# A change to a kernel

A Trainium2 kernel in raw Bass. Each change is traced through the code before it is run; then its result is given, and at the end why.

## The inputs

From the reference program:

~~~python
kernel_name = 'mk_prb_d2_jaxref_r4_d24a75'
~~~

The reference program's inputs, by name, type and shape:

~~~text
L0_attn_x: float32 [2, 2048, 256]
L0_attn_Wq: float32 [256, 256]
L0_attn_bq: float32 [256]
L0_attn_Wk: float32 [256, 256]
L0_attn_bk: float32 [256]
L0_attn_Wv: float32 [256, 256]
L0_attn_bv: float32 [256]
L0_attn_gamma: float32 [256]
L0_attn_beta: float32 [256]
L0_ffn_Wr: float32 [256, 8]
L0_ffn_br: float32 [8]
L0_ffn_W1: float32 [8, 256, 256]
L0_ffn_b1: float32 [8, 256]
L0_ffn_W2: float32 [8, 256, 256]
L0_ffn_b2: float32 [8, 256]
L1_attn_w_qkv: float32 [256, 768]
L1_attn_w_proj: float32 [256, 256]
L1_ffn_router_weight: float32 [16, 256]
L1_ffn_e_bias: float32 [16]
L1_ffn_gate_w: float32 [16, 128, 256]
L1_ffn_up_w: float32 [16, 128, 256]
L1_ffn_down_w: float32 [16, 256, 128]
L1_ffn_sh_gate_w: float32 [256, 256]
L1_ffn_sh_up_w: float32 [256, 256]
L1_ffn_sh_down_w: float32 [256, 256]
~~~

## The kernel

This version passes the check below. Parts that the changes do not touch are left out, as marked.

~~~python
from contextlib import ExitStack
import concourse.bass as bass
from concourse import mybir
P = 128
ALU = mybir.AluOpType
ACT = mybir.ActivationFunctionType
AX = mybir.AxisListType
F32 = mybir.dt.float32
BF16 = mybir.dt.bfloat16
I32 = mybir.dt.int32
U32 = mybir.dt.uint32
class Steps:
    def __init__(self, eng, sem, base=0):
        self.eng, self.sem, self.base, self.n = eng, sem, base, 0
# ... lines 15 to 24 left out
    def __init__(self, eng, sem, lanes, base=0):
        self.eng, self.sem, self.base, self.n = eng, sem, base, 0
# ... lines 27 to 35 left out
def staggered(eng, count, depth, stages, turn=2):
# ... lines 37 to 42 left out
def wait(eng, sem, value):
    if not (isinstance(value, int) and value <= 0):
        eng.wait_ge(sem, value)
# ... lines 46 to 50 left out
    for l, (acc, src, out) in each:
        lanes(l, tt, acc, src[:, :, 0:16], src[:, :, 16:32], ALU.add)
    for i in range(2, parts[0][1].shape[2] // 16):
        for l, (acc, src, out) in each:
            lanes(l, tt, acc, acc, src[:, :, 16 * i:16 * i + 16], ALU.add)
    for l, (acc, src, out) in each:
        lanes(l, tt, acc[:, :, 0:4], acc[:, :, 0:4], acc[:, :, 4:8], ALU.add)
    for l, (acc, src, out) in each:
        lanes(l, tt, acc[:, :, 8:12], acc[:, :, 8:12], acc[:, :, 12:16], ALU.add)
    for l, (acc, src, out) in each:
        lanes(l, tt, acc[:, :, 0:4], acc[:, :, 0:4], acc[:, :, 8:12], ALU.add)
    for l, (acc, src, out) in each:
        lanes(l, tt, acc[:, :, 4:6], acc[:, :, 0:4:2], acc[:, :, 1:4:2], ALU.add)
    for l, (acc, src, out) in each:
        lanes(l, tt, out, acc[:, :, 4], acc[:, :, 5], ALU.add)
    for l, _ in each:
# ... lines 67 to 81 left out
    for l, _, _, _ in each:
        lanes.join(l)
def exact_root(nc, step, a, y, w):
    tt, ts, stt = nc.vector.tensor_tensor, nc.vector.tensor_scalar, nc.vector.scalar_tensor_tensor
    r, q, hi, lo, p, e, d = w
# ... lines 87 to 103 left out
def first_weights(nc, w, beta, C, E, ctx):
# ... lines 105 to 111 left out
    w_in = nc.alloc_semaphore(name="b_w_in")
    def load(eng):
        eng.dma_start(wr[:], w["Wr"].rearrange("(k p) e -> p k e", p=P)).then_inc(w_in, 16)
        eng.dma_start(br[:], w["br"].unsqueeze(0)).then_inc(w_in, 16)
        for dst, name in ((wq, "Wq"), (wk, "Wk"), (wv, "Wv")):
            eng.dma_start(dst[:], w[name].rearrange("(k p) n -> p k n", p=P)).then_inc(w_in, 16)
        for dst, name in ((bq, "bq"), (bk, "bk")):
# ... lines 119 to 121 left out
        eng.dma_start(bt[:], beta.unsqueeze(0).to_broadcast([P, C])).then_inc(w_in, 16)
    return (wq, wk, wv, bq, bk, bv, bt, wr, br, w_in), load
def norm_and_project(nc, x_dram, xn_dram, mask_dram, kbias_dram, w, shared, load_ahead, qs_dram, ks_dram, vs_dram, ffn_dram, B, T, C, HEADS,
                     HV, ctx):
    sb = lambda name, shape, dt=F32: ctx.enter_context(nc.sbuf_tensor(name, shape, dt))
    ps = lambda name, shape, dt=F32: ctx.enter_context(nc.psum_tensor(name, shape, dt))
    sem = lambda name: nc.alloc_semaphore(name=name)
    K = C // P
    TT = 4
    CH = TT * P
    NT = B * T // P
    HT = NT // B
    N = B * T // CH
    NB = N // B
    D = C // HEADS
    E = w["Wr"].shape[1]
    SLOTS = 2
    NQ = vs_dram.shape[0] // B
    HQ = HEADS // NQ
# ... lines 141 to 143 left out
    c_ = sb("ln_c", [P, NT, C])
    hi = sb("ln_hi", [P, 4, C])
    lo = sb("ln_lo", [P, 4, C])
    q0 = sb("ln_q0", [P, 4, C])
# ... lines 148 to 166 left out
    parts = sb("b_parts", [P, 4, 3, CH], BF16)
# ... lines 168 to 189 left out
    parts_out = [sem(f"b_parts_out{i}") for i in range(4)]
# ... lines 191 to 199 left out
    with nc.Block() as block:
        @block.sync
        def _(sp):
# ... lines 203 to 209 left out
            def load_experts(b):
                sp.wait_ge(idx_ok, b + 1)
                for s in range(SLOTS):
                    e = sp.value_load(idx[0:1, b, s:s + 1], min_val=0, max_val=E - 1)
                    n = b * SLOTS + s
                    sp.dma_start(w1[:, n], w["W1"][bass.ds(e, 1)].rearrange("o (k p) n -> p (o k) n", p=P)).then_inc(exp_in[b], 16)
                    sp.dma_start(b1[:, n], w["b1"][bass.ds(e, 1)].rearrange("o (k p) -> p (o k)", p=P),
                                 allow_slow_non_contiguous=True).then_inc(exp_in[b], 16)
                    sp.dma_start(w2[:, n], w["W2"][bass.ds(e, 1)].rearrange("o (k p) n -> p (o k) n", p=P)).then_inc(exp_in[b], 16)
                    sp.dma_start(b2[:, n], w["b2"][bass.ds(e, 1)].to_broadcast([P, C])).then_inc(exp_in[b], 16)
            def store(c):
                b, u = divmod(c, NB)
                for i in range(4):
                    sp.wait_ge(parts_ok, c * 4 + (i + 1))
# ... lines 224 to 236 stand in the diff
                                 va[:, :, q * HQ:(q + 1) * HQ, :]).then_inc(va_out, 16)
                sp.wait_ge(fo_ok, c * 2 + 2)
                sp.dma_start(ffn_t[:, chunk(c)], fo[:, c % 2]).then_inc(fo_out[c % 2], 16)
            store_normed(0)
            for c in range(N):
                if c % NB == 0:
                    load_experts(c // NB)
# ... lines 244 to 249 left out
            HB = kbias_dram.shape[0] // B
            for b in range(B):
                dst = kbias_dram[b * HB:(b + 1) * HB].rearrange("h (t p) -> t h p", p=P)
                sp.dma_start(dst, kb[b * HT:(b + 1) * HT].unsqueeze(1).to_broadcast([HT, HB, P])).then_inc(stored, 16)
# ... lines 254 to 260 stand in the diff
        def _(pool):
            nc.gpsimd.memset(ident[:], 0.0).then_inc(ident_a, 1)
            pool.wait_ge(ident_a, 1)
            nc.gpsimd.affine_select(out=ident[:], in_=ident[:], compare_op=ALU.not_equal, fill=1.0, base=0,
# ... lines 265 to 267 left out
            nc.gpsimd.memset(va[:, :, :, D:D + 1], 1.0).then_inc(va_set, 1)
            def low(t0):
                for t in (t0, t0 + 1):
                    pool.wait_ge(nhi_ok, t + 1)
                    nc.gpsimd.tensor_tensor(lo[:, t % 4, :], q0[:, t % 4, :], hi[:, t % 4, :], ALU.subtract).then_inc(nlo_ok, 1)
            def last_part(c):
                for i in range(4):
                    pool.wait_ge(mid_ok, c * 4 + (i + 1))
                    nc.gpsimd.tensor_tensor(parts[:, i, 2, :], r[:, i, :], parts[:, i, 1, :], ALU.subtract).then_inc(parts_ok, 1)
# ... lines 277 to 285 left out
        def _(pe):
            pe.wait_ge(ident_ok, 1)
            def turn(n):
# ... lines 289 to 358 left out
        def _(act):
            def centre(b):
                act.wait_ge(mean_ok, b + 1)
                for t in range(b * HT, b * HT + HT):
                    nc.scalar.activation(c_[:, t, :], x[:, t, :], ACT.Identity, bias=st[:, NM, t:t + 1], scale=1.0).then_inc(centred, 1)
# ... lines 364 to 366 left out
            def quotient(t0):
                for t in (t0, t0 + 1):
                    act.wait_ge(root_ok, t // HT + 1)
                    wait(act, xn_ok, t - 3)
                    nc.scalar.activation(q0[:, t % 4, :], c_[:, t, :], ACT.Copy, scale=st[:, REC, t:t + 1]).then_inc(quot_ok, 1)
# ... lines 372 to 375 left out
            def take(c):
                for i in range(4):
                    act.wait_ge(pq_ok, c * 8 + (i + 1))
                    wait(act, r_ok, (c - 1) * 4 + i + 1 if c else 0)
                    bias = (bqs, bk)[i // 2][:, i % 2:i % 2 + 1]
# ... lines 381 to 387 stand in the diff
                act.wait_ge(exp_in[b], 16 * 4 * SLOTS)
                for i in range(4):
                    act.wait_ge(pq_ok, c * 8 + (4 + i + 1))
# ... lines 391 to 394 left out
                    nc.scalar.copy(parts[:, i, 1, :], r[:, i, :]).then_inc(mid_ok, 1)
# ... lines 396 to 425 left out
        def _(dve):
# ... lines 427 to 438 left out
            def variances(b):
                of = [slice(i * HT // 2, (i + 1) * HT // 2) for i in range(2)]
# ... lines 441 to 453 left out
            def quotient(t0):
# ... lines 455 to 470 left out
                for i, t, b in pair:
                    lanes.join(i)
                    stt(x[:, t, :], pr[:, i, :], st[:, REC, t:t + 1], q0[:, b, :], ALU.mult, ALU.add).then_inc(xn_ok, 1)
# ... lines 474 to 481 left out
            def split(c):
                for i in range(4):
                    dve.wait_ge(hi_ok, c * 4 + (i + 1))
                    wait(dve, parts_ok, (c - 1) * 4 + i + 1 if c else 0)
                    tt(r[:, i, :], qf[:, i, :], parts[:, i, 0, :], ALU.subtract).then_inc(r_ok, 1)
            def biased(c):
                wait(dve, va_ok, c * 2)
                for i in range(2):
                    dve.wait_ge(pv_ok, c * 4 + (i + 1))
                    tt(vb[:, i], pv[:, i], bv[:].unsqueeze(1).to_broadcast([P, 2, C]), ALU.add).then_inc(vb_ok, 1)
            def output(c):
# ... lines 493 to 499 left out
                for i in range(2):
                    dve.wait_ge(pv_ok, c * 4 + (2 + i + 1))
                    stt(fo[:, c % 2, 2 * i:2 * i + 2, :], pv[:, i], 0.5,
                        b2h[:, b:b + 1, :].to_broadcast([P, 2, C]), ALU.mult, ALU.add).then_inc(fo_ok, 1)
# ... lines 504 to 538 left out
def attention(nc, qs_dram, ks_dram, vs_dram, kbias_dram, mask_dram, att_dram, slots_dram, x_dram, xn_dram, ffn_dram, gamma, x1_dram,
              ahead_a, ahead_r, B, T, C, HEADS, HV, ctx):
    sb = lambda name, shape, dt=F32: ctx.enter_context(nc.sbuf_tensor(name, shape, dt))
    ps = lambda name, shape, dt=F32: ctx.enter_context(nc.psum_tensor(name, shape, dt))
    sem = lambda name: nc.alloc_semaphore(name=name)
    D = C // HEADS
    HQ = 4
    NQ = B * HEADS // HQ
# ... lines 547 to 560 stand in the diff
    for qb in range(NB):
        d = 4 * qb
        for kt in range(d):
            groups.append((qb, [(kt, 0, 512, 0)]))
        groups.append((qb, [(d, 0, 512, 0)]))
        groups.append((qb, [(d + 1, 128, 384, 0), (d + 3, 384, 128, 384)]))
        groups.append((qb, [(d + 2, 256, 256, 0)]))
    NG, N1 = len(groups), len(first)
    ends = [i for i, f in enumerate(first) if f[2] + f[3] == (f[1] + 1) * P]
    last = [max(g for g in range(NG) if groups[g][0] == qb) for qb in range(NB)]
# ... lines 571 to 577 left out
    def plan():
        steps, done, spent, passed, chain_, waiting = [], 0, 0.0, 0.0, [], []
        def chain_step():
            if chain_:
                k, m, qb = chain_.pop(0)
                steps.append(("max", m, qb, k))
                if k == 5:
                    waiting.append((len(steps), m, qb))
        def first_steps(due):
            nonlocal done, spent
            while done < NQ * N1 and spent + cost1[done % N1] / sum(cost1) / 2 <= due:
                m, i = divmod(done, N1)
                steps.append(("first", m, i, 0))
                spent += cost1[i] / sum(cost1)
                done += 1
                chain_step()
                if i in done_at:
                    chain_.extend((k, m, done_at.index(i)) for k in range(6))
                    chain_step()
        for j in range(NQ * NG + LAG + 1):
            n, g = divmod(j, NG)
            for hh in range(HQ):
                if n < NQ:
                    first_steps(passed + lead(passed))
                if waiting and (len(steps) >= waiting[0][0] + 6 or n == NQ):
                    _, m, qb = waiting.pop(0)
                    steps.append(("rows", m, qb, 0))
                if done == NQ * N1:
                    chain_step()
                if n < NQ:
                    steps.append(("score", n, g, hh))
                    passed += width[g] / sum(width) / HQ
            if LAG <= j < NQ * NG + LAG:
                vn, vg = divmod(j - LAG, NG)
                steps.append(("values", vn, vg, 0))
                if vg in last:
                    steps.append(("take", vn, last.index(vg), 0))
            if j >= LAG + 1:
                tn, tg = divmod(j - LAG - 1, NG)
                if tg in last:
                    steps.append(("turn", tn, last.index(tg), 0))
# ... lines 619 to 624 stand in the diff
    prob = sb("c_prob", [P, NP, HQ, QB])
    osb = sb("c_osb", [P, QB])
    idf = sb("c_idf", [P, P])
    idb = sb("c_idb", [P, P], BF16)
    negk = sb("c_negk", [P, P], BF16)
    cut = sb("c_cut", [P, W1])
    spare = sb("c_spare", [P, 2, W1])
    mx = sb("c_mx", [P, HQ, KT, T // W1])
    nm = sb("c_nm", [P, HQ, KT])
    nr = sb("c_nr", [P, HQ, KT])
    msp = sb("c_msp", [P, HQ, 3, 4], BF16)
    mT = sb("c_mT", [12 * HQ, P], BF16)
    maskq = sb("c_maskq", [P, NQ, KT])
    rec = sb("c_rec", [P, 4, HQ])
    att = sb("c_att", [P, 2, KT, HQ * D])
    G = sb("c_gamma", [P, C])
    TT, NCH, NQB = 4, KT // 4, NQ // B
    part = sb("c_part", [P, NQB, TT, C // NQB])
    ff = sb("c_ff", [P, TT, C])
    stats = sb("c_stats", [P, KT, 6])
    mean, diff, var, root, one, scale = (sb(f"c_{n}", [P, KT]) for n in ("mean", "diff", "var", "root", "one", "scale"))
# ... lines 646 to 660 stand in the diff
    first_ok = sem("c_first_ok")
    max_ok = sem("c_max_ok")
    split_ok = sem("c_split_ok")
    mturn_ok = sem("c_mturn_ok")
    mtake_ok = sem("c_mtake_ok")
# ... lines 666 to 668 left out
    att_ok = sem("c_att_ok")
    chain = sem("c_chain")
    chain2 = sem("c_chain2")
    att_out = [sem(f"c_att_out{i}") for i in range(2)]
    spare_ok = sem("c_spare_ok")
    NZ, XW = 24, slots_dram.shape[1]
    NSLOT = slots_dram.shape[0] // P
# ... lines 676 to 699 stand in the diff
            for n in range(NQ):
                b = n * HQ // HEADS
                sp.dma_start(maskq[:, n], mask_dram[:, b * KT:(b + 1) * KT]).then_inc(mask_in, 16)
            for kind, n, a, hh in steps:
                if kind == "rows":
                    rows(n, a)
                    if n == 0 and a == 0:
                        load(1, 1)
                elif kind == "values" and a == NG - 1 and n + 2 < NQ:
# ... lines 709 to 715 left out
        def _(pool):
            nc.gpsimd.memset(idf[:], 0.0)
            nc.gpsimd.memset(idb[:], 0.0)
            nc.gpsimd.memset(cut[:], 0.0)
            nc.gpsimd.memset(negk[:], 0.0).then_inc(const_p, 1)
            pool.wait_ge(const_p, 1)
            for t in (idf, idb):
                nc.gpsimd.affine_select(out=t[:], in_=t[:], compare_op=ALU.not_equal, fill=1.0, base=0,
                                        pattern=[[-1, P]], channel_multiplier=1)
            nc.gpsimd.affine_select(out=cut[:, W1 - P:], in_=cut[:, W1 - P:], compare_op=ALU.is_ge, fill=NEG, base=0,
                                    pattern=[[-1, P]], channel_multiplier=1)
            nc.gpsimd.affine_select(out=negk[:], in_=negk[:], compare_op=ALU.is_ge, fill=NEG, base=0,
# ... lines 728 to 735 stand in the diff
                if g:
                    pool.wait_ge(filled, 16 * g)
                nc.gpsimd.iota(zero[:].bitcast(I32)[:, :, C:C + 1], pattern=[[P, NZ], [1, 1]], base=B * T * TOP_K + g * NZ * P,
                               channel_multiplier=1).then_inc(zero_ok, 1)
                pool.wait_ge(zero_ok, g + 2)
                pool.dma_start(slots_dram.rearrange("(n p) c -> p n c", p=P)[:, g * NZ:(g + 1) * NZ, :], zero[:]).then_inc(filled, 16)
            def sum_ahead(c):
                tiles = slice(c * TT, (c + 1) * TT)
                rows = lambda a: a.rearrange("(n p) c -> p n c", p=P)[:, tiles, :]
                pool.dma_start(ahead_a[:, c], rows(xn_dram)).then_inc(ahead_in, 16)
                pool.dma_start(ahead_r[:, c], rows(x_dram)).then_inc(ahead_in, 16)
                wait(pool, sum_ok, 2 * c)
                pool.dma_start(ff[:], rows(ffn_dram)).then_inc(part_in, 16)
                for q in range(NQB):
                    pool.dma_start(part[:, q], att_dram[:, q, tiles, :]).then_inc(part_in, 16)
# ... lines 751 to 753 left out
                nc.gpsimd.tensor_tensor(a, a, part[:], ALU.add).then_inc(sum_ok, 1)
# ... lines 755 to 757 left out
            for n in range(NQ):
# ... lines 759 to 761 left out
                pool.wait_ge(att_ok, n * NB + NB)
# ... lines 763 to 767 left out
                        sum_ahead(c)
            for i in range(2):
                pool.wait_ge(att_out[i], 16 * NQ // 2)
            pool.wait_ge(filled, 16 * (NSLOT // NZ))
# ... lines 772 to 803 stand in the diff
                    mm.then_inc(score_ok, 1)
                elif kind == "values":
                    qb, pieces = groups[a]
                    if a == 0:
                        pe.wait_ge(v_in[s], n // 2 * 16 + 16)
                    if a == 0 or groups[a - 1][0] != qb:
                        wait(pe, take_ok, n * NB + qb)
                    pe.wait_ge(exp_ok, (n * NG + a + 1) * HQ)
                    for kt, q0, qn, at in pieces:
                        for h in range(HQ):
                            mm = nc.tensor.matmul(po[HV * h:HV * h + HV, q0:q0 + qn], vh[:, s, kt, h, :],
                                                  prob[:, a % NP, h, at:at + qn], start=(kt == 0),
                                                  stop=(a in last and kt == pieces[-1][0]),
                                                  tile_position=(0, HV * h))
# ... lines 818 to 829 stand in the diff
                if kind != "score":
                    continue
                u = (n * NG + g) * HQ + hh
                w = sum(p[2] for p in groups[g][1])
                act.wait_ge(score_ok, u + 1)
                if hh == 0:
                    wait(act, values_ok, n * NG + g - (NP - 1))
                nc.scalar.activation(prob[:, g % NP, hh, 0:w], pst[:, u % NS, 0:w], ACT.Exp).then_inc(exp_ok, 1)
        @block.vector
# ... lines 839 to 845 stand in the diff
            step_a = Steps(dve, ahead_chain)
            def ahead_statistics(src, i):
                for t in (2 * i, 2 * i + 1):
                    ins = nc.vector.bn_stats(stats[:, t, :], src[:, t, :])
                if i == KT // 2 - 1:
                    step_a(ins)
# ... lines 852 to 869 left out
            def ahead_normalise(src, i):
                for t in (2 * i, 2 * i + 1):
                    ins = ts(A_[:, t, :], src[:, t, :], mean[:, t:t + 1], scale[:, t:t + 1], ALU.subtract, ALU.mult)
# ... lines 873 to 882 left out
            H = KT // 2
            def ahead(i):
# ... lines 885 to 894 left out
                elif i < 3 * H + 2:
                    ahead_residual(*divmod(i - 2 * H - 2, 2))
                elif i < 4 * H + 2:
                    ahead_statistics(R_, i - 3 * H - 2)
                elif i == 4 * H + 2:
                    ahead_variance(1e-5)
                elif i == 4 * H + 3:
                    ahead_scale()
# ... lines 903 to 926 stand in the diff
                        dve.wait_ge(max_ok, n * N1 + done_at[a] + 1)
                        nc.vector.tensor_reduce(nm[:, :, of], mx[:, :, of, :], AX.X, ALU.max).then_inc(chain, 1)
                    else:
                        dve.wait_ge(chain, base + hh)
                    if hh == 1:
                        nc.vector.tensor_scalar(nm[:, :, of], nm[:, :, of], 0.0, -1.0, ALU.max, ALU.mult).then_inc(chain, 1)
                    elif hh == 2:
                        nc.vector.tensor_copy(msp[:, :, 0, :], nm[:, :, of]).then_inc(chain, 1)
                    elif hh == 3:
                        tt(nr[:, :, of], nm[:, :, of], msp[:, :, 0, :], ALU.subtract).then_inc(chain, 1)
                    elif hh == 4:
                        nc.vector.tensor_copy(msp[:, :, 1, :], nr[:, :, of]).then_inc(chain, 1)
                    elif hh == 5:
                        tt(msp[:, :, 2, :], nr[:, :, of], msp[:, :, 1, :], ALU.subtract).then_inc(split_ok, 1)
# ... lines 941 to 947 stand in the diff
                    nc.vector.tensor_copy(osb[:], po[:]).then_inc(take_ok, 1)
                elif kind == "turn":
                    if n == 0 and a == 0:
# ... lines 951 to 957 stand in the diff
                    if a == 0 and n >= 2:
                        dve.wait_ge(att_out[n % 2], 16 * (n // 2))
                    dst = att[:, n % 2, a * 4:a * 4 + 4, :].rearrange("p t (h d) -> p t h d", d=D)
                    tt(dst, o[:, :, :, 0:D], rec[:].unsqueeze(3).to_broadcast([P, 4, HQ, D]), ALU.mult).then_inc(att_ok, 1)
            for i in range(slices, 5 * H + 4):
                ahead(i)
def join_and_project(nc, x_dram, xn_dram, att_dram, ffn_dram, gamma, x1_dram, rows_dram, turned_dram, wqkv, router_w, ahead, QT, KT,
                     V1, QL, KL, prob, spare, B, T, C, M, ctx):
    sb = lambda name, shape, dt=F32: ctx.enter_context(nc.sbuf_tensor(name, shape, dt))
    ps = lambda name, shape, dt=F32: ctx.enter_context(nc.psum_tensor(name, shape, dt))
    sem = lambda name: nc.alloc_semaphore(name=name)
    K, TT = C // P, 4
    CH = TT * P
    NCH = T // CH
    NQ = 4
# ... lines 973 to 977 left out
    at = sb("d_at", [P, 2, NQ, TT, C // NQ])
# ... lines 979 to 983 left out
    NR, E = prob.shape[1], prob.shape[2]
# ... lines 985 to 999 left out
    rest_in = [sem(f"d_rest_in{i}") for i in range(2)]
# ... lines 1001 to 1011 left out
    N = B * NCH
# ... lines 1013 to 1019 left out
    with nc.Block() as block:
        @block.sync
        def _(sp):
            def load_attention(m):
# ... lines 1024 to 1026 left out
                for q in range(NQ):
                    sp.dma_start(at[:, s, q], att_dram[:, NQ + q, m * TT:(m + 1) * TT, :]).then_inc(in_ok[s], 16)
            def load_rest(m):
                s, n = m % 2, NCH + m
                wait(sp, x1_ok, m - 1)
                sp.dma_start(x[:, s], place(x_dram, n)).then_inc(rest_in[s], 16)
                sp.dma_start(ff[:, s], place(ffn_dram, n)).then_inc(rest_in[s], 16)
# ... lines 1034 to 1039 left out
            sp.dma_start(G[:], gamma.unsqueeze(0).to_broadcast([P, C])).then_inc(w_in, 16)
# ... lines 1041 to 1052 left out
        def _(act):
# ... lines 1054 to 1058 left out
            def normalise(i, src, dst, done):
                def body(m):
# ... lines 1061 to 1065 left out
                    for t in range(TT):
                        ins = nc.scalar.activation(dst[:, s, t, :], src[:, s, t, :], ACT.Identity, bias=nb[:, i, s, t:t + 1],
# ... lines 1068 to 1087 left out
            def take_values(n):
                b, u = divmod(n, NCH)
                for i in range(2):
                    act.wait_ge(pv_ok, n * 2 + (i + 1))
                    dst = V1[:, b, :, u * TT + 2 * i:u * TT + 2 * i + 2, :].rearrange("p q t e -> p t q e")
# ... lines 1093 to 1107 left out
        def _(pe):
            pe.wait_ge(id_ok, 1)
            def turn(n):
                wait(pe, xs_ok, n)
                if n < NCH:
                    src = ahead[:, n]
                else:
                    pe.wait_ge(y1_ok, n - NCH + 1)
                    src = y1[:, n % 2]
# ... lines 1117 to 1156 left out
        def _(dve):
            tt, ts = nc.vector.tensor_tensor, nc.vector.tensor_scalar
            def steps(i, m, per_chunk):
                return Steps(dve, chain[i], m * per_chunk)
            def statistics(step, src, i, s, eps):
                for t in range(TT):
                    ins = nc.vector.bn_stats(stats[:, i, t, :], src[:, t, :])
# ... lines 1164 to 1183 left out
            def attended(m):
# ... lines 1185 to 1188 left out
                ins = tt(o[:, s].rearrange("p t (q e) -> p q t e", q=NQ), at[:, s],
# ... lines 1190 to 1220 left out
            for i in range(2 * K):
                dst = (QL, KL)[i // K][:].rearrange("p (b k) m -> p k b m", k=K)[:, i % K]
# ... lines 1223 to 1225 left out
def landmarks_and_kernel3(nc, QL, KL, KS, KTb, Vb, VTb, qbd, KT, V1, tbd, e_bias, comb, rank, picked, ends, place, share, GR, TOPG, TOPK, SCALE, T, M, D, NPR, ctx):
    sb = lambda name, shape, dt=F32: ctx.enter_context(nc.sbuf_tensor(name, shape, dt))
    ps = lambda name, shape, dt=F32: ctx.enter_context(nc.psum_tensor(name, shape, dt))
    sem = lambda name: nc.alloc_semaphore(name=name)
    NT = T // P
    HT = T // 2
# ... lines 1232 to 1248 left out
    s3_ok, mx_ok, ex_ok, tr_ok, ta_ok, u_ok, uc_ok, w_ok, rs_ok, ts_ok, o_ok, mh_ok = (
        sem(f"t_{n}") for n in ("s3_ok", "mx_ok", "ex_ok", "tr_ok", "ta_ok", "u_ok", "uc_ok", "w_ok",
                                "rs_ok", "ts_ok", "o_ok", "mh_ok"))
    NR, E = comb.shape[1], comb.shape[2]
# ... lines 1253 to 1267 left out
    by = sb("r_by", [P, NR, E])
# ... lines 1269 to 1271 left out
    BM = QL.shape[1]
# ... lines 1273 to 1275 left out
    qs = sb("l_qs", [P, BM, M])
# ... lines 1277 to 1279 left out
    mx, sm, cm = (sb(f"l_{n}", [P, NPR]) for n in ("mx", "sm", "cm"))
    l_chain, hm_ok, ones_ok, ks_ok, q_ok, s2_ok, d_ok, e_ok = (
        sem(f"l_{n}") for n in ("chain", "hm_ok", "ones_ok", "ks_ok", "q_ok", "s2_ok", "d_ok", "e_ok"))
# ... lines 1283 to 1285 left out
    HALF = NPR // 2
# ... lines 1287 to 1597 left out
def inverse(nc, KTb, Vb, VTb, tbd, W, comb, rank, ends, place, share, owner, rows_dram, xrows, slots_dram, early, TOPK, NPR, ITERS,
            ctx):
    sb = lambda name, shape, dt=F32: ctx.enter_context(nc.sbuf_tensor(name, shape, dt))
    ps = lambda name, shape, dt=F32: ctx.enter_context(nc.psum_tensor(name, shape, dt))
    sem = lambda name: nc.alloc_semaphore(name=name)
    NG, M = NPR // 4, VTb.shape[2]
    two = [slice(h * M, (h + 1) * M) for h in range(2)]
    At, X = (sb(f"i_{n}", [P, NPR, M]) for n in ("At", "X"))
# ... lines 1606 to 1608 left out
    NR, E = comb.shape[1], comb.shape[2]
    NT = owner.shape[1]
    C = xrows.shape[2] - 16
# ... lines 1612 to 1614 left out
    by = sb("r_by2", [P, NR, E])
    before = sb("r_before", [1, NT, E])
# ... lines 1617 to 1619 left out
    pm = ps("i_pm", [P, 2 * NG, 4 * P])
# ... lines 1621 to 1739 left out
def kernel1(nc, QT, KS, W, wproj, x1_dram, load_ahead, place, share, xrows, slots_dram, early, B, T, C, M, D, ctx):
    sb = lambda name, shape, dt=F32: ctx.enter_context(nc.sbuf_tensor(name, shape, dt))
    ps = lambda name, shape, dt=F32: ctx.enter_context(nc.psum_tensor(name, shape, dt))
    sem = lambda name: nc.alloc_semaphore(name=name)
# ... lines 1744 to 1746 left out
    NT = T // P
    N, DEPTH = B * NT, 8
# ... lines 1749 to 1756 left out
    mx, sm, rs = (sb(f"k_{n}", [P, 2, H]) for n in ("mx", "sm", "rs"))
# ... lines 1758 to 1763 left out
    id0, id_ok, hm_ok, w_in, kbd_ok, chain_p, max_ok, sum_ok = (
        sem(f"k_{n}") for n in ("id0", "id_ok", "hm_ok", "w_in", "kbd_ok", "chain_p", "max_ok", "sum_ok"))
    tag_ok, sent = sem("k_tag_ok"), sem("k_sent")
    TOPK, NR = place.shape[1], place.shape[2]
# ... lines 1768 to 1770 left out
    at = lambda a, n, u, s: a.rearrange("(n p) c -> n p c", p=P)[bass.ds(u + s * NT, 1)][0]
    with nc.Block() as block:
# ... lines 1773 to 1807 left out
        def _(pe):
# ... lines 1809 to 1821 left out
            def turn(n, u, s):
# ... lines 1823 to 1859 left out
        def _(dve):
            dve.wait_ge(hm_ok, 1)
            for bk in range(B * K):
                ins = nc.vector.tensor_tensor(kbd[:, bk], KS[:, bk:bk + 1, :].to_broadcast([P, H8, M]), over(hm[:], M), ALU.mult)
# ... lines 1864 to 1883 left out
def expert_weights(nc, gw, uw, dw, sgw, suw, sdw, C, I, E, NSH, ctx):
# ... lines 1885 to 1887 left out
    w_in = nc.alloc_semaphore(name="x_w_in")
    def load(eng):
        for e0, n, gs, us, ds in ((0, E, gw, uw, dw), (E, NSH, sgw, suw, sdw)):
# ... lines 1891 to 1895 left out
def experts(nc, turned_dram, gu, d, w_in, owner, y4_space, x2, slots_dram, parts_dram, out_dram, N, C, I, E, NSH,
            TOPK, ctx):
    sb = lambda name, shape, dt=F32: ctx.enter_context(nc.sbuf_tensor(name, shape, dt))
    sem = lambda name: nc.alloc_semaphore(name=name)
    K, CH, TT = C // P, 512, 4
    NCH, NR = N // CH, N // P
    NS = owner.shape[1]
# ... lines 1903 to 1919 left out
    ps = ctx.enter_context(nc.psum_tensor("x_ps", [P, 8, CH], F32))
    pg = ps[:, 0:4].rearrange("p (s i) n -> p s i n", i=2)
    py = ps[:, 4:8].rearrange("p (s b) (t c) -> p s (b t) c", s=2, c=C)
# ... lines 1923 to 1938 left out
    NQ = NCH * NSH
    with nc.Block() as block:
        @block.sync
        def _(sp):
# ... lines 1943 to 1951 left out
            for c in range(NCH):
                src = parts_dram[0:N * TOPK].rearrange("(n p k) c -> p n (k c)", p=P, k=TOPK)
# ... lines 1954 to 2069 left out
        def _(dve):
            tt = nc.vector.tensor_tensor
            for n in range(1, NU + 3):
# ... lines 2073 to 2085 left out
                if 0 <= m < NU:
# ... lines 2087 to 2090 left out
                    tt(yr[:, m % YB], pyr[:, m % 2], tags[:, 2 * m:2 * m + 2, 1:2].to_broadcast([P, 2, C]), ALU.mult).then_inc(yr_ok, 1)
# ... lines 2092 to 2098 left out
            def add_routed(c, ranks):
                s = c % 2
                of = lambda k: y4[:, s, :, k * C:(k + 1) * C]
# ... lines 2102 to 2107 left out
            def add_residual(c):
                b, u = divmod(c * TT, x2.shape[2] // P)
                mine = x2[:, b * K:(b + 1) * K, u * P:(u + TT) * P].rearrange("p k (t n) -> p t k n", n=P)
                part = acc[:, c % 2].rearrange("p t (k n) -> p t k n", n=P)
# ... lines 2112 to 2126 left out
def two_layers(nc, x, Wq, bq, Wk, bk, Wv, bv, gamma, beta, Wr, br, W1, b1, W2, b2, w_qkv, w_proj, router_wT, e_bias,
               gate_w, up_w, down_w, sh_gate_w, sh_up_w, sh_down_w, out):
    B, T, C = x.shape
    N = B * T
    HEADS, HV = 16, 32
    DA = C // HEADS
    NQ = B * HEADS // 4
    NPR = B * HEADS // 2
    M, ITERS = 64, 6
    E, GROUPS, TOP_GROUPS, TOP_K, SCALE = 16, 4, 2, 4, 2.5
    I = gate_w.shape[2]
    NSH = sh_gate_w.shape[1]
    flat = lambda a: a.rearrange("b t c -> (b t) c")
    dram = lambda name, shape, dt=F32: nc.dram_tensor(name, shape, dt).ap()
# ... lines 2141 to 2148 stand in the diff
    x1 = dram("s_x1", [N, C])
    XW = C + 16
    NSLOT = -(-(N * TOP_K + E * (P - 1)) // P // 8) * 8
    rows_dram = dram("s_rows", [N, C])
    turned = dram("s_turned", [N // 512, P, C // P, 512])
# ... lines 2154 to 2160 stand in the diff
                shared, load = first_weights(nc, w, beta, C, Wr.shape[1], first)
                with ExitStack() as c:
                    norm_and_project(nc, flat(x), xn, mask, kbias, w, shared, load, qs, ks, vs, ffn, B, T, C, HEADS, HV, c)
        QT = kept.enter_context(nc.sbuf_tensor("QT", [P, B * C // P, T], F32))
        ahead_r, ahead = (QT[:, i * C // P:(i + 1) * C // P].rearrange("p k t -> p (k t)").rearrange("p (n t c) -> p n t c", t=4, c=C)
                          for i in range(2))
        with nc.cleanup_on_exit():
            with ExitStack() as c:
                attention(nc, rows(qs), rows(ks), vs, kbias, mask, att, slots, flat(x), xn, ffn, gamma, x1, ahead, ahead_r,
                          B, T, C, HEADS, HV, c)
        with nc.cleanup_on_exit():
            with ExitStack() as layer:
                place = layer.enter_context(nc.sbuf_tensor("place", [P, TOP_K, N // P], I32))
                share = layer.enter_context(nc.sbuf_tensor("share", [P, TOP_K, N // P], F32))
                owner = layer.enter_context(nc.sbuf_tensor("owner", [1, NSLOT], I32))
                EARLY = 64
                with ExitStack() as lm:
                    sb = lambda name, shape: lm.enter_context(nc.sbuf_tensor(name, shape, F32))
                    KS = sb("KS", [P, B * C // P, M])
                    W = sb("W", [P, NPR, 32])
                    xrows = sb("x_rows", [P, N // P, XW])
                    KT = xrows[:].rearrange("p n c -> p (n c)")[:, 0:B * C // P * T].rearrange("p (a t) -> p a t", t=T)
                    with ExitStack() as k23:
                        s2 = lambda name, shape: k23.enter_context(nc.sbuf_tensor(name, shape, F32))
                        comb = s2("comb", [P, N // P, E])
                        rank = s2("r_rank", [P, 2, N // P, E])
                        ends = s2("r_ends", [P, E])
# ... lines 2188 to 2191 left out
                        with ExitStack() as kv:
                            s3 = lambda name, shape: kv.enter_context(nc.sbuf_tensor(name, shape, F32))
                            V1 = s3("V1", [P, B, NPR // B, T // P, 32])
                            QL, KL = (s3(n, [P, B * C // P, M]) for n in ("QL", "KL"))
# ... lines 2196 to 2219 left out
    C = a['L0_attn_x'].shape[2]
    I = a['L1_ffn_gate_w'].shape[1]
# ... lines 2222 to 2238 left out
~~~

## The check

Each version is built for the chip and then run in the instruction-level simulator with its race detector on. The run must end, and the outputs must be finite and agree with the reference within bounds. A version can fail by a data race, a semaphore race, a deadlock, NaN or inf, wrong values, a read of memory that it has not written, or a refusal by the build. The simulator fills memory that was never written with NaN and refuses most reads of bytes that still belong to an earlier tile.

## Change 1, to the kernel above

~~~diff
--- before.py
+++ after.py
@@ -224,13 +224,14 @@
                     dst = (qs_dram, ks_dram)[i // 2]
                     m = i % 2
                     hi, mid, lo = (parts[:, i, p:p + 1, :] for p in range(3))
-                    dst = dst[:, :, u * CH:(u + 1) * CH][b * C + m * P:b * C + m * P + P]
+                    first, second = (dst[f][b * C + m * P:b * C + m * P + P, :, u * CH:(u + 1) * CH] for f in range(2))
                     if i < 2:
-                        rows = ((0, 3, parts[:, i]), (3, 2, parts[:, i, 0:2]), (5, 1, hi))
+                        rows = ((first[:, 0:2], parts[:, i, 0:2]), (first[:, 2:3], hi), (second[:, 0:2], parts[:, i, 1:3]), (second[:, 2:3], hi))
                     else:
-                        rows = ((0, 3, hi.to_broadcast([P, 3, CH])), (3, 2, mid.to_broadcast([P, 2, CH])), (5, 1, lo))
-                    for r0, nr, src in rows:
-                        sp.dma_start(dst[:, r0:r0 + nr, :], src).then_inc(parts_out[i], 16)
+                        rows = ((first[:, 0:2], hi.to_broadcast([P, 2, CH])), (first[:, 2:3], mid), (second[:, 0:1], mid),
+                                (second[:, 1:3], parts[:, i, 0:3:2]))
+                    for to, src in rows:
+                        sp.dma_start(to, src).then_inc(parts_out[i], 16)
                 sp.wait_ge(va_ok, c * 2 + 2)
                 for q in range(NQ):
                     sp.dma_start(vs_dram[b * NQ + q][:, u * TT:(u + 1) * TT],
@@ -254,7 +255,7 @@
             sp.wait_ge(stored, 16 * (N + 1 + B))
             sp.wait_ge(va_out, 16 * NQ * N)
             for i in range(4):
-                sp.wait_ge(parts_out[i], 16 * 3 * N)
+                sp.wait_ge(parts_out[i], 16 * 4 * N)
             for i in range(2):
                 sp.wait_ge(fo_out[i], 16 * N // 2)
         @block.gpsimd
@@ -381,7 +382,7 @@
                     nc.scalar.activation(qf[:, i, :], pq[:, i % 2, :], ACT.Relu, bias=bias,
                                          scale=0.25 if i < 2 else 1.0).then_inc(qf_ok, 1)
                     act.wait_ge(qf_ok, c * 4 + (i + 1))
-                    wait(act, parts_out[i], c * 48)
+                    wait(act, parts_out[i], c * 64)
                     nc.scalar.copy(parts[:, i, 0, :], qf[:, i, :]).then_inc(hi_ok, 1)
             def hidden(c):
                 b = c // NB
@@ -547,14 +548,14 @@
     QB = 512
     NB = T // QB
     KT = T // P
-    R0, R1 = 6 * D + 1, 6 * D + 4
+    RT, RC = P // 2, P // 2 - 3 * D
     NEG = -2.0 ** 32
     BF16_ONES = 0x3F803F80
     W1 = 512
-    NF, NS = 3, 3
+    NS = 3
     first = []
     for qt in range(KT):
-        for hh in range(HQ):
+        for hh in range(0, HQ, 2):
             for i, k0 in enumerate(range(0, (qt + 1) * P, W1)):
                 first.append((hh, qt, k0, min(W1, (qt + 1) * P - k0), i))
     groups = []
@@ -619,6 +620,8 @@
         assert done == NQ * N1 and not waiting and not chain_
         return steps
     steps = plan()
+    uses = [(kind, n * {"first": N1, "rows": NB, "turn": NB}[kind] + a + 1)
+            for kind, n, a, hh in steps if kind in ("first", "rows", "turn")]
     qa = sb("c_qa", [P, 2, HQ, T], BF16)
     ka = sb("c_ka", [P, 2, HQ, T], BF16)
     vh = sb("c_vh", [P, 2, KT, HQ, HV])
@@ -646,15 +649,16 @@
     g_in, part_in, ahead_in, sum_ok = sem("c_g_in"), sem("c_part_in"), sem("c_ahead_in"), sem("c_sum_ok")
     ahead_chain, x1_ok, x1_out = sem("c_ahead_chain"), sem("c_x1_ok"), sem("c_x1_out")
     A_, R_ = (a.rearrange("p c t e -> p (c t) e") for a in (ahead_a, ahead_r))
-    pf = ps("c_pf", [P, NF, W1])
+    pf = ps("c_pf", [P, 2, 2, W1])
     pst = ps("c_pst", [P, NS, QB])
     po = ps("c_po", [P, QB])
-    pm = ps("c_pm", [P, QB])
-    qk_in = [[sem(f"c_qk_in{i}_{h}") for h in range(HQ)] for i in range(2)]
+    main_in = [[sem(f"c_main_in{i}_{h}") for h in range(HQ)] for i in range(2)]
+    rest_in = [sem(f"c_rest_in{i}") for i in range(2)]
     v_in = [sem(f"c_v_in{i}") for i in range(2)]
     mask_in = sem("c_mask_in")
     const_p = sem("c_const_p")
-    ones_ok, mx_ok = [sem(f"c_ones_ok{i}") for i in range(2)], sem("c_mx_ok")
+    main_ok, rest_ok = ([sem(f"c_{n}_ok{i}") for i in range(2)] for n in ("main", "rest"))
+    mx_ok = sem("c_mx_ok")
     score_ok = sem("c_score_ok")
     exp_ok = sem("c_exp_ok")
     values_ok = sem("c_values_ok")
@@ -676,24 +680,34 @@
     TOP_K = 4
     zero = sb("c_zero", [P, NZ, XW])
     zero_ok, filled = sem("c_zero_ok"), sem("c_filled")
-    pmb = pm[:].bitcast(BF16)
+    main_at = [RT * (hh % 2) for hh in range(HQ)]
+    rest_at = [RT - r for r in main_at]
+    EVEN, ODD = slice(0, HQ, 2), slice(1, HQ, 2)
+    words = lambda a, r0, s, heads: a[r0:r0 + RC, s, heads, :].bitcast(U32)
     with nc.Block() as block:
         @block.sync
         def _(sp):
             def load(m, s):
+                of = lambda a, f, hh: a[f][(m * HQ + hh) * 3 * D:(m * HQ + hh + 1) * 3 * D]
                 for hh in range(HQ):
-                    h = m * HQ + hh
-                    sp.dma_start(qa[0:6 * D, s, hh, :], qs_dram[bass.ds(h * (6 * D), 6 * D)]).then_inc(qk_in[s][hh], 16)
-                    sp.dma_start(ka[0:6 * D, s, hh, :], ks_dram[bass.ds(h * (6 * D), 6 * D)]).then_inc(qk_in[s][hh], 16)
-                    if hh == 0:
-                        sp.wait_ge(ones_ok[s], 2)
-                    sp.dma_start(ka[6 * D:6 * D + 1, s, hh, :],
-                                 kbias_dram[bass.ds(m * HQ + hh, 1)]).then_inc(qk_in[s][hh], 16)
+                    r = slice(main_at[hh] + RC, main_at[hh] + RT)
+                    sp.dma_start(qa[r, s, hh, :], of(qs_dram, 0, hh)).then_inc(main_in[s][hh], 16)
+                    sp.dma_start(ka[r, s, hh, :], of(ks_dram, 0, hh)).then_inc(main_in[s][hh], 16)
+                sp.wait_ge(main_ok[s], 4)
+                for hh in range(HQ):
+                    sp.dma_start(ka[main_at[hh]:main_at[hh] + 1, s, hh, :],
+                                 kbias_dram[m * HQ + hh:m * HQ + hh + 1]).then_inc(main_in[s][hh], 16)
+                for hh in range(HQ):
+                    r = slice(rest_at[hh] + RC, rest_at[hh] + RT)
+                    sp.dma_start(qa[r, s, hh, :], of(qs_dram, 1, hh)).then_inc(rest_in[s], 16)
+                    sp.dma_start(ka[r, s, hh, :], of(ks_dram, 1, hh)).then_inc(rest_in[s], 16)
                 sp.dma_start(vh[:, s], vs_dram[bass.ds(m, 1)][0]).then_inc(v_in[s], 16)
             def rows(m, qb):
                 sp.wait_ge(mtake_ok, m * NB + qb + 1)
+                if m < 2 and qb == 0:
+                    sp.wait_ge(rest_ok[m], 4)
                 for hh in range(HQ):
-                    sp.dma_start(qa[R0:R1, m % 2, hh, qb * QB:(qb + 1) * QB].rearrange("c (t n) -> c t n", n=P),
+                    sp.dma_start(qa[rest_at[hh]:rest_at[hh] + 3, m % 2, hh, qb * QB:(qb + 1) * QB].rearrange("c (t n) -> c t n", n=P),
                                  mT[12 * hh:12 * hh + 12, :]).then_inc(rows_in, 16)
             load(0, 0)
             sp.dma_start(G[:], gamma.unsqueeze(0).to_broadcast([P, C])).then_inc(g_in, 16)
@@ -728,8 +742,11 @@
                                     pattern=[[1, P]], channel_multiplier=-1).then_inc(const_p, 1)
             pool.wait_ge(const_p, 2)
             for s in range(2):
-                nc.gpsimd.memset(ka[6 * D:, s].rearrange("p b t -> p (b t)").bitcast(U32), BF16_ONES).then_inc(ones_ok[s], 1)
-            pool.wait_ge(ones_ok[1], 2)
+                nc.gpsimd.memset(words(ka, 0, s, EVEN), 0).then_inc(main_ok[s], 1)
+                nc.gpsimd.memset(words(ka, RT, s, ODD), 0).then_inc(main_ok[s], 1)
+                nc.gpsimd.memset(words(ka, RT, s, EVEN), BF16_ONES).then_inc(rest_ok[s], 1)
+                nc.gpsimd.memset(words(ka, 0, s, ODD), BF16_ONES).then_inc(rest_ok[s], 1)
+            pool.wait_ge(rest_ok[1], 2)
             nc.gpsimd.memset(zero[:], 0.0).then_inc(zero_ok, 1)
             pool.wait_ge(zero_ok, 1)
             def fill(g):
@@ -772,32 +789,49 @@
         @block.tensor
         def _(pe):
             pe.wait_ge(const_p, 2)
-            turns = rows = 0
+            used = 0
+            def free_slot():
+                nonlocal used
+                if used >= 2:
+                    kind, count = uses[used - 2]
+                    if kind == "first":
+                        pe.wait_ge(max_ok, count)
+                    elif kind == "rows":
+                        pe.wait_ge(mtake_ok, count)
+                    else:
+                        pe.wait_ge(att_ok, count)
+                used += 1
+                return (used - 1) % 2
             for kind, n, a, hh in steps:
                 s = n % 2
                 if kind == "first":
                     fh, qt, k0, kn, _ = first[a]
-                    i = n * N1 + a
                     if qt == 0:
-                        pe.wait_ge(qk_in[s][fh], n // 2 * 48 + 48)
-                    wait(pe, max_ok, i - (NF - 1))
-                    nc.tensor.matmul(pf[:, i % NF, 0:kn], qa[0:R0, s, fh, qt * P:(qt + 1) * P], ka[0:R0, s, fh, k0:k0 + kn],
-                                     start=True, stop=True).then_inc(first_ok, 1)
+                        for h in (fh, fh + 1):
+                            pe.wait_ge(main_in[s][h], n // 2 * 48 + 48)
+                    slot = free_slot()
+                    for h in (fh, fh + 1):
+                        r = slice(main_at[h], main_at[h] + RT)
+                        mm = nc.tensor.matmul(pf[:, slot, h - fh, 0:kn], qa[r, s, h, qt * P:(qt + 1) * P], ka[r, s, h, k0:k0 + kn],
+                                              start=True, stop=True, tile_position=(main_at[h], 0))
+                    mm.then_inc(first_ok, 1)
                 elif kind == "rows":
                     pe.wait_ge(split_ok, n * NB + a + 1)
-                    wait(pe, att_ok, turns)
-                    nc.tensor.transpose(pmb[0:12 * HQ, 0:P], msp[:].rearrange("p h c t -> p (h c t)"), idb[:]).then_inc(mturn_ok, 1)
-                    rows += 1
+                    slot = free_slot()
+                    nc.tensor.transpose(pf[:, slot, 0, 0:P // 2].bitcast(BF16)[0:12 * HQ], msp[:].rearrange("p h c t -> p (h c t)"),
+                                        idb[:]).then_inc(mturn_ok, 1)
                 elif kind == "score":
                     qb, pieces = groups[a]
+                    if a == 0 and hh == 0:
+                        pe.wait_ge(rest_in[s], n // 2 * 128 + 128)
                     if hh == 0 and (a == 0 or groups[a - 1][0] != qb):
                         pe.wait_ge(rows_in, (n * NB + qb + 1) * 64)
                     u = (n * NG + a) * HQ + hh
                     wait(pe, exp_ok, u - (NS - 1))
                     for kt, q0, qn, at in pieces:
                         diag = kt >= 4 * qb
-                        mm = nc.tensor.matmul(pst[:, u % NS, at:at + qn], ka[0:R1, s, hh, kt * P:(kt + 1) * P],
-                                              qa[0:R1, s, hh, qb * QB + q0:qb * QB + q0 + qn],
+                        mm = nc.tensor.matmul(pst[:, u % NS, at:at + qn], ka[:, s, hh, kt * P:(kt + 1) * P],
+                                              qa[:, s, hh, qb * QB + q0:qb * QB + q0 + qn],
                                               start=True, stop=not diag)
                         if diag:
                             mm = nc.tensor.matmul(pst[:, u % NS, at:at + P], idb[:], negk[:], start=False, stop=True)
@@ -818,12 +852,10 @@
                     mm.then_inc(values_ok, 1)
                 elif kind == "turn":
                     pe.wait_ge(take_ok, n * NB + (a + 1))
-                    wait(pe, att_ok, turns)
-                    wait(pe, mtake_ok, rows)
+                    slot = free_slot()
                     for t in range(4):
-                        mm = nc.tensor.transpose(pm[:, t * P:(t + 1) * P], osb[:, t * P:(t + 1) * P], idf[:])
+                        mm = nc.tensor.transpose(pf[:, slot, 0, t * P:(t + 1) * P], osb[:, t * P:(t + 1) * P], idf[:])
                     mm.then_inc(turn_ok, 1)
-                    turns += 1
         @block.scalar
         def _(act):
             for kind, n, g, hh in steps:
@@ -839,7 +871,10 @@
         def _(dve):
             nc.vector.memset(mx[:], 0.0).then_inc(mx_ok, 1)
             for s in range(2):
-                nc.vector.memset(qa[6 * D:, s].rearrange("p b t -> p (b t)").bitcast(U32), BF16_ONES).then_inc(ones_ok[s], 1)
+                nc.vector.memset(words(qa, 0, s, EVEN), BF16_ONES).then_inc(main_ok[s], 1)
+                nc.vector.memset(words(qa, RT, s, ODD), BF16_ONES).then_inc(main_ok[s], 1)
+                nc.vector.memset(words(qa, RT, s, EVEN), 0).then_inc(rest_ok[s], 1)
+                nc.vector.memset(words(qa, 0, s, ODD), 0).then_inc(rest_ok[s], 1)
             dve.wait_ge(mx_ok, 1)
             dve.wait_ge(const_p, 2)
             tt, ts = nc.vector.tensor_tensor, nc.vector.tensor_scalar
@@ -903,24 +938,27 @@
                 else:
                     ahead_normalise(R_, i - 4 * H - 4)
             LAST = max(j for j, s in enumerate(steps) if s[0] in ("first", "max", "rows"))
-            slices = 0
+            slices = used = 0
             for j, (kind, n, a, hh) in enumerate(steps):
                 if kind == "score" and j > LAST and hh % 2 == 0 and slices < 5 * H + 4:
                     ahead(slices)
                     slices += 1
+                if kind in ("first", "rows", "turn"):
+                    slot = used % 2
+                    used += 1
                 if kind == "first":
                     fh, qt, k0, kn, part = first[a]
-                    i = n * N1 + a
-                    dve.wait_ge(first_ok, i + 1)
+                    dve.wait_ge(first_ok, n * N1 + a + 1)
                     if k0 + kn == (qt + 1) * P:
                         e = n * len(ends) + ends.index(a)
-                        if e >= 2:
-                            dve.wait_ge(max_ok, (e - 2) // len(ends) * N1 + ends[(e - 2) % len(ends)] + 1)
-                        nc.vector.tensor_tensor_reduce(spare[:, e % 2, 0:kn], pf[:, i % NF, 0:kn], cut[:, W1 - kn:], 1.0, 0.0,
-                                                       ALU.add, ALU.max, mx[:, fh, qt, part:part + 1]).then_inc(max_ok, 1)
+                        if e >= 1:
+                            dve.wait_ge(max_ok, (e - 1) // len(ends) * N1 + ends[(e - 1) % len(ends)] + 1)
+                        for h in range(2):
+                            ins = nc.vector.tensor_tensor_reduce(spare[:, h, 0:kn], pf[:, slot, h, 0:kn], cut[:, W1 - kn:], 1.0, 0.0,
+                                                                 ALU.add, ALU.max, mx[:, fh + h, qt, part:part + 1])
+                        ins.then_inc(max_ok, 1)
                     else:
-                        nc.vector.tensor_reduce(mx[:, fh, qt, part:part + 1], pf[:, i % NF, 0:kn], AX.X,
-                                                ALU.max).then_inc(max_ok, 1)
+                        nc.vector.tensor_reduce(mx[:, fh:fh + 2, qt, part], pf[:, slot, :, 0:kn], AX.X, ALU.max).then_inc(max_ok, 1)
                 elif kind == "max":
                     of, base = slice(4 * a, 4 * a + 4), (n * NB + a) * 5
                     if hh == 0:
@@ -941,7 +979,7 @@
                 elif kind == "rows":
                     dve.wait_ge(mturn_ok, n * NB + a + 1)
                     wait(dve, rows_in, (n * NB + a) * 64)
-                    nc.vector.tensor_copy(mT[:], pmb[0:12 * HQ, 0:P]).then_inc(mtake_ok, 1)
+                    nc.vector.tensor_copy(mT[:], pf[:, slot, 0, 0:P // 2].bitcast(BF16)[0:12 * HQ]).then_inc(mtake_ok, 1)
                 elif kind == "take":
                     dve.wait_ge(values_ok, n * NG + (last[a] + 1))
                     wait(dve, turn_ok, n * NB + a)
@@ -951,7 +989,7 @@
                         dve.wait_ge(mask_in, 16 * NQ)
                     dve.wait_ge(turn_ok, n * NB + (a + 1))
                     step = Steps(dve, chain2, n * (3 * NB) + 3 * a)
-                    o = pm[:].rearrange("p (t h e) -> p t h e", t=4, h=HQ)
+                    o = pf[:, slot, 0, :].rearrange("p (t h e) -> p t h e", t=4, h=HQ)
                     step(nc.vector.tensor_scalar(rec[:], o[:, :, :, D], 1e-30, None, ALU.max))
                     step(nc.vector.reciprocal(rec[:], rec[:]))
                     step(tt(rec[:], rec[:], over(maskq[:, n, a * 4:a * 4 + 4], HQ), ALU.mult))
@@ -2141,8 +2179,8 @@
     xn = dram("s_xn", [N, C])
     mask = dram("s_mask", [P, N // P])
     kbias = dram("s_kbias", [B * HEADS, T], BF16)
-    qs = dram("s_qs", [B * C, 6, T], BF16)
-    ks = dram("s_ks", [B * C, 6, T], BF16)
+    qs = dram("s_qs", [2, B * C, 3, T], BF16)
+    ks = dram("s_ks", [2, B * C, 3, T], BF16)
     vs = dram("s_vs", [NQ, P, T // P, 4, HV])
     ffn = dram("s_ffn", [N, C])
     att = dram("s_att", [P, NQ, T // P, 4 * DA])
@@ -2154,7 +2192,7 @@
     slots = dram("s_slots", [NSLOT * P, XW])
     parts = dram("s_parts", [N * TOP_K + NSLOT * P, C])
     w = dict(Wq=Wq, Wk=Wk, Wv=Wv, bq=bq, bk=bk, bv=bv, Wr=Wr, br=br, W1=W1, b1=b1, W2=W2, b2=b2)
-    rows = lambda a: a.rearrange("c s t -> (c s) t")
+    rows = lambda a: a.rearrange("f c s t -> f (c s) t")
     with ExitStack() as kept:
         with nc.cleanup_on_exit():
             with ExitStack() as first:
~~~

### Trace

1. Hunks in order.
- `store`: `qs_dram`/`ks_dram` become two families of three rows. Four DMAs per `i` instead of three, on `parts_out[i]`.
- Final wait becomes `16 * 4 * N`, and the reuse wait becomes `c * 64`.
- Constants: RT, RC replace R0, R1; NF is dropped; `first` steps over head pairs.
- `uses` is a new list of users of the shared PSUM slots.
- PSUM: `pf` is [P,2,2,512] and `pm` goes. Semaphores: `main_in`, `rest_in`, `main_ok`, `rest_ok`.
- `load` and `rows` use new partitions of `qa`/`ka`.
- Pool and Vector memsets fill 16-row strips; Pool then waits on `rest_ok[1]`.
- PE: `free_slot`, paired matmuls with `tile_position`, transposes into `pf`, 128-row score.
- Vector: `slot`, paired reductions, `spare[:, h]`, `mT` and `o` from `pf`.
- DRAM shapes and the `rows` lambda.

2. Products. q families are (hi, mid, hi) and (mid, lo, hi). k families are (hi, hi, mid) and (mid, hi, lo), the last two from `parts[:, i, 0:3:2]`. Paired: hh, mh, hm, then mm, lh, hl. The old layout gave hh, mh, lh, hm, mm, hl, so it is the same six.

3. Counts in `store`. Both branches list four entries, so each chunk adds 64. At c=0 the wait is skipped, at c=1 it is 64, and at the end 64·N. Only completed totals are awaited, which agrees.

4. Row geometry. C=256 with 16 heads gives D=16, RT=64, RC=16. Head 0: main 0..63, rest 64..127; head 1 is swapped. DMAs fill 16..63 and 80..127; memsets fill 0..15 and 64..79. `of` takes 48 rows at `(m*HQ+hh)*48` of the flattened (c s) axis, in step with `h*D` channels of three. All 128 rows are written.

5. Constants. Main: `qa` ones, `ka` zeros with kbias on row `main_at`, so kbias is added once. Rest: `ka` ones, `qa` zeros with three split-maximum rows on `rest_at`. The 128-row score gives bias plus three parts, as before.

6. Does PE read main rows before they are filled? `sp.wait_ge(main_ok[s], 4)` counts 2 from Pool and 2 from Vector, then kbias is loaded. PE waits `n // 2 * 48 + 48` for both heads: q, k and kbias. Ordered.

7. Rest rows. `rest_in[s]` gets 4·2·16=128 per load, matching the wait. The strips reach PE through `sp.wait_ge(rest_ok[m], 4)` in `rows` for m=0,1, then `rows_in`. The three-row DMA cannot precede the zero memset.

8. PSUM sums: `pf` 4 banks, `pst` 3, `po` 1, which is 8. The two paired matmuls sit on row tiles 0 and 64. Could they collide? The PSUM page of the Trainium skill warns about different row tiles writing one bank; here `h - fh` picks different banks. The increment is on the second, and the tensor engine page says matmuls complete in program order.

9. Slot reuse. Use 0 takes slot 0, use 1 slot 1, use 2 waits for use 0. A `first` waits `max_ok` = n*N1+a+1, a `rows` waits `mtake_ok`, a `turn` waits `att_ok`; each is incremented once per step after its last read of `pf`. Vector counts `used` over the same three kinds, so slots match. Both walk `steps` in one order, so the reuse waits point only backwards.

10. `spare`. At e=0 there is no wait; at e=1 the count of `ends[0]` is awaited before both halves are rewritten. Sound. The plain reduction writes [P,2] from [P,2,kn], two banks read by one instruction, which the skill's errata notes permit.

11. Planner. Shared halves of `first` shorten the distance between chains. At a head-group border the next group's first block now has 8 entries. Step k=5 falls on entry 5 and the next k=2 (which rewrites `msp`) on entry 10, with two chain steps and scores between, so `rows` gets its six steps in time. At the start, the burst must reach k=5 plus six steps before the first score: about 19 pairs, against 27 single entries before, a larger share of the cost. `lead` and `cost1` are in left-out lines, so this cannot be settled and is not counted as a fault.

12. Transposes. `pf[:, slot, 0, 0:64].bitcast(BF16)[0:48]` is [48,128], matching 48 columns of `msp` transposed. The view lies in one bank. `words` bitcasts a strip with a stepped head axis and contiguous T, an even count; this is a plausible four-byte view.

13. Pool's own wait. Increments of `rest_ok[1]`: Pool's `memset(words(ka, RT, 1, EVEN), BF16_ONES)` and its ODD twin, 2; Vector's `memset(words(qa, RT, 1, EVEN), 0)` and its ODD twin, 2. The total is 4. Pool runs `pool.wait_ge(rest_ok[1], 2)`. Which two meet it? Pool's two, Vector's two, or one of each. Before the change `ones_ok[1]` had one increment from each engine and the wait for 2 named the full total. Does anything order Vector's increments against this wait? Pool has waited only on its own `const_p`; Vector's memsets come after only `mx` with no wait. Nothing does.

14. Consequence. The following `memset(zero[:])` touches other bytes. Yet different increments can meet the wait, and Vector's remaining ones are unordered with it. The other waits on `main_ok` and `rest_ok` ask for 4, so this is the only partial one.

15. Weighing. Numbers, banks, slots and row contents hold up. The partial wait on a semaphore raised by two unordered engines is present on every schedule and sits at the start of the attention block. The planner's hidden lead is a lesser risk of deadlock. The forecast is a semaphore race at `pool.wait_ge(rest_ok[1], 2)`.

Verdict before the run: it fails with a semaphore race (chance of passing: 27 in 100).

### Result

The version failed with a semaphore race.

~~~text
SemaphoreRace: Pool (I-3401) waits for semaphore $124 c_rest_ok1 >= 2, which can be met by DVE (I-12939) (incremented it to 1), DVE (I-12940) (incremented it to 2) and also by Pool (I-3398) (incremented it to 3), Pool (I-3399) (incremented it to 4): on hardware the wait may pass after either.
~~~

## Trying a fix

Step 13 found this fault. In the message, I-12939 and I-12940 are the two DVE increments of c_rest_ok1, and I-3398 and I-3399 are Pool's. The wait must name the total of 4, as every printed wait on `main_ok` and `rest_ok` in `load` and `rows` already does.

~~~diff
--- before.py
+++ after.py
@@ -747,5 +747,5 @@
                 nc.gpsimd.memset(words(ka, RT, s, EVEN), BF16_ONES).then_inc(rest_ok[s], 1)
                 nc.gpsimd.memset(words(ka, 0, s, ODD), BF16_ONES).then_inc(rest_ok[s], 1)
-            pool.wait_ge(rest_ok[1], 2)
+            pool.wait_ge(rest_ok[1], 4)
             nc.gpsimd.memset(zero[:], 0.0).then_inc(zero_ok, 1)
             pool.wait_ge(zero_ok, 1)
~~~

With 4 awaited, both increments from Pool and both from Vector are needed, so no subset can meet the wait. Vector's four pairs of memsets stand before its waits on `mx_ok` and `const_p`, so they need nothing from Pool and no cycle arises. The remaining risk is a second fault behind this one, most likely in the schedule that the partly unseen planner makes over two shared slots. The counts that are printed agree, which favours a pass. Chance of passing: 77 in 100.

The patched version deadlocked.

~~~text
DeadlockException: Deadlock detected!
simulate(): machine quiescent with 6 timeline(s) still parked — deadlock:
  Core 0: SP waits for DVE, DVE waits for PE, PE waits for SP.
  Core 0: SP is stuck at I-3070 (DMACopy, kernel.py:710): c_mtake_ok (Sem133) is 1 and must be >= 2. DVE I-13070 (TensorCopy, kernel.py:982) would add 1, but comes 8 instructions after I-13061, where DVE is stuck; 30 more instructions would add to it.
  Core 0: DVE is stuck at I-13061 (EventSemaphore, just before kernel.py:957): c_first_ok (Sem129) is 29 and must be >= 30. PE I-3659 (Matmult, kernel.py:815) would add 1, but comes 3 instructions after I-3655, where PE is stuck; 610 more instructions would add to it.
[cut]
~~~

### A second try, on top of the first

The semaphore race is gone; a deadlock that it hid now shows in the printed part of a cut message. SP waits for `c_mtake_ok` 2, the `rows` step of group 0, block 1. DVE waits for `c_first_ok` 30, which PE has not reached; PE's own line is cut, but it waits for SP, so most likely for `rows_in` 128 at the first score of that block. With 24 paired entries up to the end of block 1 in a group, that chain starts at entry 23 and k=5 follows entry 28, the 29th; with the old 48 entries up to there, k=5 came at entry 52, a smaller share. `rows` then waits six more steps, behind the score. `lead` is left out, so the planner must itself place `rows` before the score, taking the pending row first, then chain steps, and a further `first` only when both are empty.

~~~diff
--- before.py
+++ after.py
@@ -607,4 +607,12 @@
                     chain_step()
                 if n < NQ:
+                    while ("rows", n, groups[g][0], 0) not in steps:
+                        if waiting:
+                            _, m, qb = waiting.pop(0)
+                            steps.append(("rows", m, qb, 0))
+                        elif chain_:
+                            chain_step()
+                        else:
+                            first_steps(spent + cost1[done % N1] / sum(cost1) / 2)
                     steps.append(("score", n, g, hh))
                     passed += width[g] / sum(width) / HQ
~~~

Every score now follows the `rows` step of its block in the common list, so its `rows_in` wait points backwards. The forced call repeats the expression that `first_steps` compares, so it adds one entry. Taking chain steps first avoids needing the next group's load, and a pending row goes out before `msp` is rewritten in the loop. Left are the loads behind left-out waits, a natural burst that rewrites `msp` too early, and wrong values hidden until now; these weigh moderately. Chance of passing: 73 in 100.

The patched version passed the check.

The run confirms that both faults are gone in the simulator; the patched version was not run on a chip. The loop cures the deadlock, and gives up the six-step distance where a row is forced. The wait for 4 also holds Pool for Vector's strips, which `zero` does not need. The 24 entries and entry 28 rest on the left-out `done_at`. That PE was stuck on `rows_in` is inferred from the cycle and the printed code, since PE's own line is cut. In another plan than the one that ran, a burst inside `first_steps` could still reach k=2 before a pending row; a flush there would close it.

## Why change 1 failed

Race: a wait for at least a count is ambiguous when increments it did not count can meet it in place of those it counted, and are ordered neither after the wait nor after those it counted. Before the change `ones_ok[1]` had one increment from each engine, so its wait for 2 named the full total.

Deadlock: where engines walk one common step list, a wait closes a cycle when its producer needs a later step of the engine that waits; having each producer earlier in the list rules that out. A block's first score waits for `rows_in`, which needs its `rows` step, but `plan` placed that step by `lead` and a six-step distance alone. Before the change the chain steps, tied to single entries, ended at a smaller share of a group's cost; pairing heads halves the entries and moves that end later.

By the printed code, Pool then writes `zero`, which no strip shares, and `rows` asked for all 4 of `rest_ok[m]`. The deadlock is a cycle of waits, which a chip would likely meet too.

The trace in hindsight. The forecast named the first fault rightly, by step 13. Recounted: 4 DMAs × 16 = 64 per chunk, 8 × 16 = 128 per load of `rest_in`, 3 × 16 = 48 per head of `main_in`, PSUM 4 + 3 + 1 = 8 banks. Step 4 uses C=256, which the input list prints. Step 11 looked at the start and at the border between head groups, and left the timing open because `lead` and `cost1` are left out; the fault lay in group 0, at the first score of block 1. Step 9 checked that slot waits point backwards; the same test on `rows_in` was owed. Step 15 named a planner deadlock but called it the lesser risk; the run with the race mended showed it, and the patched version, which forces the order in `plan`, passed.

To carry over. When a change adds increments to a semaphore that two unordered engines raise, recount every wait on it, including a wait kept from before: each increment that a wait does not count, and that could meet it in place of one it counts, must be ordered after the wait or after the increments that it counts; naming the full total is the simplest way. When a change makes the steps of a planned order coarser, check that no wait's producer has come to need a later step of the engine that waits; a planner that places each producer before its wait makes sure of it.
